# A change to a kernel

A Trainium2 kernel in raw Bass. Each change is traced through the code before it is run; then its result is given, and at the end why.

## The inputs

From the reference program:

~~~python
kernel_name = 'mk_vit_tower_d1_tok_img256_r4_7facf1'
~~~

The reference program's inputs, by name, type and shape:

~~~text
x: float32 [64, 64, 64, 3]
L0_tok_fc0_w: float32 [3, 32]
L0_tok_fc0_b: float32 [32]
L0_tok_sw0: float32 [32, 32, 20, 20]
L0_tok_cw0: float32 [32, 32]
L0_tok_cb0: float32 [32]
L0_tok_sw1: float32 [32, 32, 20, 20]
L0_tok_cw1: float32 [32, 32]
L0_tok_cb1: float32 [32]
L0_tok_sw2: float32 [32, 32, 20, 20]
L0_tok_cw2: float32 [32, 32]
L0_tok_cb2: float32 [32]
L0_tok_sw3: float32 [32, 32, 20, 20]
L0_tok_cw3: float32 [32, 32]
L0_tok_cb3: float32 [32]
L0_tok_fc1_w: float32 [32, 64]
L0_tok_fc1_b: float32 [64]
L0_tok_fc2_w: float32 [64, 1]
L0_tok_fc2_b: float32 [1]
L0_attn_Wq: float32 [64, 64]
L0_attn_bq: float32 [64]
L0_attn_Wk: float32 [64, 64]
L0_attn_bk: float32 [64]
L0_attn_Wv: float32 [64, 64]
L0_attn_bv: float32 [64]
L0_attn_Wo: float32 [64, 64]
L0_attn_bo: float32 [64]
L0_ffn_gate_w: float32 [64, 16]
L0_ffn_gate_b: float32 [16]
L0_ffn_w1: float32 [16, 64, 128]
L0_ffn_b1: float32 [16, 128]
L0_ffn_w2: float32 [16, 128, 64]
L0_ffn_b2: float32 [16, 64]
L0_ffn_gamma: float32 [64]
L0_ffn_beta: float32 [64]
~~~

## The kernel

This version passes the check below. Parts that the changes do not touch are left out, as marked.

~~~python
import numpy as np
import concourse.bass as bass
from concourse import mybir
from contextlib import ExitStack
IMAGES, H, W, C, MODES, LAYERS = 64, 64, 64, 32, 20, 4
GROUPS = 2
GI = IMAGES // GROUPS
WL = W // 2
KH4, KHH = 4, MODES // 4
KHP = 32
SPEC = KHH * MODES * 2
MIXN = 10
MIXS = KHH * MODES // MIXN
MF = MIXN * 2 * GI
F1F = 64
TOK, D, E, F = IMAGES * H, 64, 16, 128
CH = 1024
# ... lines 18 to 24 stand in the diff
assert GROUPS <= 2
def dft_constants():
    k, w, h = np.arange(MODES), np.arange(W), np.arange(H)
# ... lines 28 to 46 left out
def token_tower(nc, x, dft, mix_w, conv_w, conv_b, fc0_w, fc1_w, fc1_b, fc2_w, fc2_b, h_dram):
    f32 = mybir.dt.float32
    ALU, ACT, AX = mybir.AluOpType, mybir.ActivationFunctionType, mybir.AxisListType
    ds = bass.ds
    with ExitStack() as ctx:
        def sb(name, shape, dt=f32):
            return ctx.enter_context(nc.sbuf_tensor(name, shape, dt))
        def sem(name):
            return ctx.enter_context(nc.semaphore(name))
        stored_b = sb("stored_b", [128, GI, 1024])
        spec = sb("spec", [128, KHH * MODES, 2, GI])
        mix_slot = [sb(f"mix_slot{u}", [128, MIXN, 128]) for u in range(2)]
# ... lines 59 to 66 left out
        ident, fwd_w = consts[:, 384:512], consts[:, 512:552]
# ... lines 68 to 71 left out
        xt_sb = sb("xt_sb", [97, 128])
# ... lines 73 to 87 stand in the diff
        ld_mix = [sem(f"ld_mix{u}") for u in range(2)]
        pe_xt, pe_x, pe_bt, pe_y, pe_s = sem("pe_xt"), sem("pe_x"), sem("pe_bt"), sem("pe_y"), sem("pe_s")
        pe_tt, pe_u, pe_mix, pe_fc1, pe_fc2 = sem("pe_tt"), sem("pe_u"), sem("pe_mix"), sem("pe_fc1"), sem("pe_fc2")
        act_pix, act_b, act_mix, act_g = sem("act_pix"), sem("act_b"), sem("act_mix"), sem("act_g")
# ... lines 92 to 100 stand in the diff
        block = ctx.enter_context(nc.Block())
# ... lines 102 to 108 left out
        @block.sync
        def _(sp):
            for s in counted:
# ... lines 112 to 118 stand in the diff
                sp.dma_start(x_in[u][:, :], x[ds(g * GI + i, 1)].rearrange("b p f -> p (b f)")).then_inc(ld_x[u], 16)
            def load_mix(s, u, free):
                after(sp, pe_mix, free)
                sp.dma_start(mix_slot[u][:, :, :].rearrange("p m o -> p (m o)"),
                             mix_w[ds(s, 1)].rearrange("s p f -> p (s f)")).then_inc(ld_mix[u], 16)
            with sp.Fori(0, GROUPS) as g:
# ... lines 125 to 129 left out
                steps = LAYERS * MIXS
                load_mix(0, 0, g * (steps - 1))
                load_mix(1, 1, g * steps)
# ... lines 133 to 143 stand in the diff
            gp.memset(xt_sb[:, :], 1.0).then_inc(init_done, 1)
            with gp.Fori(0, GROUPS) as g:
                with gp.Fori(0, LAYERS) as layer:
                    base = (g * LAYERS + layer) * GI
                    steps = (g * LAYERS + layer + 1) * (MIXS // 2)
# ... lines 149 to 151 left out
                    def stage(i, u, reads):
                        if reads is not None:
                            after(gp, pe_x, reads)
                        gp.sem_inc(passed, 1)
                        gp.tensor_copy(stage_b[u][:, :, :].rearrange("p a b -> p (a b)"),
                                       stored_b[:, ds(i, 1), :].rearrange("p a b -> p (a b)")).then_inc(pool_st, 1)
                        gp.tensor_copy(stage_t[u][:, :, :].rearrange("p a b -> p (a b)"),
                                       spec[:, :, :, ds(i, 1)].rearrange("p a b c -> p (a b c)")).then_inc(pool_st, 1)
# ... lines 160 to 166 left out
        def _(pe):
            mm = pe.matmul
# ... lines 169 to 171 left out
            def transpose_pixels(n):
                after(pe, act_pix, n + 1)
                for b in range(8):
                    src = pix[:, b, :, :].rearrange("p c w -> p (c w)")
# ... lines 176 to 195 left out
            def inverse_w(v):
                after(pe, dve_tt, v + 1)
                after(pe, dve_u, v)
                t = tt_sb[:, :, :].rearrange("p k o -> p (k o)")
                mm(u_ps[:, 0, :], inv_w, t[:, 0:512], start=True, stop=True)
                mm(u_ps[:, 1, 0:128], inv_w, t[:, 512:640], start=True, stop=True).then_inc(pe_u, 1)
# ... lines 202 to 210 left out
            def transpose_x(m, u, lds, n_before):
                pe.wait_ge(ld_x[u], lds)
                after(pe, act_b, n_before)
                pe.transpose(t_ps[0:96, 0, 0:128], x_in[u][:, :], ident).then_inc(pe_xt, 1)
# ... lines 215 to 219 left out
            def mix(g, layer):
                gl = g * LAYERS + layer
                after(pe, dve_s, gl * GI + GI)
# ... lines 223 to 236 stand in the diff
                after(pe, act_mix, done)
            with pe.Fori(0, GROUPS) as g:
# ... lines 239 to 254 left out
                with pe.Fori(0, LAYERS - 1) as layer:
                    mix(g, layer)
                    v0, n0, f0 = (g * LAYERS + layer) * GI, nb + (layer + 1) * GI, (g * LAYERS + layer + 1) * GI
# ... lines 258 to 272 left out
                mix(g, LAYERS - 1)
# ... lines 274 to 316 stand in the diff
            pix_f = pix[:, :, :, :].rearrange("p a c w -> p (a c w)")
            x_f = x_ps.rearrange("p a b -> p (a b)")
            t_f = t_ps.rearrange("p a b -> p (a b)")
            def to_pixels(n, func):
                after(act, pe_x, n + 1)
                after(act, pe_bt, n)
                act.activation(pix_f, x_f, func).then_inc(act_pix, 1)
            def store_b(n, dst):
                after(act, pe_bt, n + 1)
                act.activation(dst, t_f, ACT.Copy).then_inc(act_b, 1)
            with act.Fori(0, GROUPS) as g:
# ... lines 328 to 335 left out
                def mix_evac(layer):
# ... lines 337 to 344 stand in the diff
                        after(act, pe_y, (g * LAYERS + layer + 1) * GI + i)
# ... lines 346 to 349 left out
                def head(m):
                    for c in range(4):
                        after(act, pe_fc1, m * 4 + c + 1)
                        after(act, pe_fc2, m * 4 + c - 1 if c >= 2 else m * 4)
                        act.activation(g_sb[:, c % 2, :], y_ps[:, c % 2, :], ACT.Gelu, bias=fc1b_sb[:, :]).then_inc(act_g, 1)
# ... lines 355 to 363 left out
        def _(dve):
            dve.memset(u_ps, 0.0).then_inc(init_done, 1)
            dve.wait_ge(ld_const, 16 * (NCONST - 1))
            dve.tensor_scalar(convb_sb[:, :], convb_raw[:, :], float(H * W) ** 0.5, None, ALU.mult).then_inc(dve_cb, 1)
# ... lines 368 to 374 left out
            def turn_u(v, n):
                after(dve, pe_u, v + 1)
                after(dve, pe_x, n)
                src = u_ps.rearrange("p a (k o) -> p o (a k)", o=C)
                dve.transpose(u_sb[:, :, :, :].rearrange("p b o w -> p o b w"), src).then_inc(dve_u, 1)
            def turn_y(f):
                after(dve, pe_y, f + 1)
                after(dve, pe_s, f)
                src = y_ps.rearrange("p a (b c w) -> p c (a b) w", b=4, w=4)
                dve.transpose(y_sb[:, :, :].rearrange("p k c -> p c k"), src).then_inc(dve_y, 1)
            def keep_spec(f, i):
                after(dve, pe_s, f + 1)
                dve.tensor_copy(spec[:, :, :, ds(i, 1)].rearrange("p a b c -> p (a b c)"), s_ps).then_inc(dve_s, 1)
            with dve.Fori(0, GROUPS) as g:
                nb = g * (LAYERS + 1) * GI
                def copy_xt(m, n):
                    after(dve, pe_xt, m + 1)
                    after(dve, pe_x, n)
                    dve.tensor_copy(xt_sb[0:96, :], t_ps[0:96, 0, 0:128]).then_inc(dve_xt, 1)
# ... lines 394 to 403 left out
                def mix_evac(layer):
# ... lines 405 to 412 stand in the diff
                with dve.Fori(0, LAYERS - 1) as layer:
                    mix_evac(layer)
                    v0, n0, f0 = (g * LAYERS + layer) * GI, nb + (layer + 1) * GI, (g * LAYERS + layer + 1) * GI
# ... lines 416 to 427 left out
                mix_evac(LAYERS - 1)
# ... lines 429 to 449 stand in the diff
    with ExitStack() as ctx:
        def sb(name, shape, dt=f32):
# ... lines 452 to 457 stand in the diff
        tok_n = sb("tok_n", [128, CT, D])
        xt = sb("xt", [D + 1, CH])
        q_t = sb("q_t", [D, CH])
# ... lines 461 to 469 left out
        x_hl = sb("x_hl", [128, CH], f32r)
# ... lines 471 to 477 left out
        oh2 = sb("oh2", [128, CT, E])
# ... lines 479 to 488 stand in the diff
        tok_o = sb("tok_o", [128, CT, D])
# ... lines 490 to 495 stand in the diff
        b1_sb = sb("b1_sb", [128, E])
# ... lines 497 to 500 left out
        w1_h = sb("w1_h", [128, E, F], f32r)
        w1_l = sb("w1_l", [128, E, F], f32r)
        w2_hl = sb("w2_hl", [128, E, 2, D], f32r)
        b2_hl = sb("b2_hl", [2 * E, 2, D], f32r)
        sel = sb("sel", [2 * E, E, 128], f32r)
        bank = ctx.enter_context(nc.psum_tensor("bank", [128, 8, 512], f32))
        ld_attn, ld_moe, ld_tok = sem("ld_attn"), sem("ld_moe"), sem("ld_tok")
        st_out = sem("st_out")
        weights_cut, tail_init = sem("weights_cut"), sem("tail_init")
        t_pe, t_act, t_dve = sem("t_pe"), sem("t_act"), sem("t_dve")
        up_done, relu_done, gated_done = sem("up_done"), sem("relu_done"), sem("gated_done")
# ... lines 512 to 521 stand in the diff
        @block.sync
# ... lines 523 to 532 stand in the diff
                sp.dma_start(whole(dst), src).then_inc(ld_moe, 16)
            def store(c):
# ... lines 535 to 542 stand in the diff
        @block.gpsimd
        def _(gp):
            gp.iota(iota_u[:, :], pattern=[[1, E]], base=0, channel_multiplier=0).then_inc(tail_init, 1)
            gp.wait_ge(ld_moe, 16 * NMOE)
            gp.tensor_copy(whole(sel), whole(sel_raw)).then_inc(weights_cut, 1)
            gp.tensor_copy(b2_hl[:, 0, :], b2_raw[:, :]).then_inc(weights_cut, 1)
            gp.tensor_copy(whole(w1_h), whole(w1_raw)).then_inc(weights_cut, 1)
# ... lines 550 to 552 left out
            gp.tensor_tensor(whole(w1_l), whole(w1_raw), whole(w1_h).bitcast(f32), ALU.subtract).then_inc(weights_cut, 1)
# ... lines 554 to 556 left out
        def _(pe):
            mm = pe.matmul
            pe.wait_ge(ld_attn, 16 * NATTN)
            pe.wait_ge(tail_init, 4)
            with pe.Fori(0, TOK // CH) as c:
                def when(s, k, total):
                    pe.wait_ge(s, c * total + k)
# ... lines 564 to 575 stand in the diff
                                  start=True, stop=True)
                    last.then_inc(t_pe, 1)
                for t in range(CT):
# ... lines 579 to 585 stand in the diff
                    for b in range(2):
                        tk = slice(t * 128 + b * 64, t * 128 + b * 64 + 64)
                        last = mm(bank[b * 64:(b + 1) * 64, 0, t * 64:(t + 1) * 64], q_t[:, tk], k_t[:, tk],
                                  start=True, stop=True, skip_group_check=True)
                last.then_inc(t_pe, 1)
                when(t_dve, PLACE["p"], nd)
# ... lines 592 to 598 stand in the diff
                last.then_inc(t_pe, 1)
                when(t_dve, PLACE["o"], nd)
# ... lines 601 to 603 left out
                last.then_inc(t_pe, 1)
                when(t_dve, PLACE["n2_hl"], nd)
                for t in range(CT):
                    last = pe.transpose(bank[:, t // 4, cols(t)],
# ... lines 608 to 614 stand in the diff
                last.then_inc(t_pe, 1)
                when(t_dve, PLACE["g"], nd)
                for t in range(CT):
                    last = pe.transpose(bank[0:2 * E, 4 + t // 4, cols(t)],
                                        gate_hl[:, t, :, :].rearrange("p a e -> p (a e)").bitcast(f32), ident[:, :])
                last.then_inc(t_pe, 1)
                pe.wait_ge(weights_cut, 7)
# ... lines 622 to 636 stand in the diff
                    if e == 0:
                        mm(z, b2_hl[:, :, :].rearrange("p a d -> p (a d)"), gate_t[:, half * HALF:(half + 1) * HALF],
# ... lines 639 to 656 stand in the diff
            act.wait_ge(ld_moe, 16 * NMOE)
            with act.Fori(0, TOK // CH) as c:
                def when(s, k, total):
                    act.wait_ge(s, c * total + k)
                npe, nd, steps = STEPS["pe"], STEPS["dve"], EXPERT_STEPS
                def two(b, parts):
                    return bank[0:parts, b:b + 2, :].rearrange("p b f -> p (b f)")
# ... lines 664 to 703 stand in the diff
                root("var3")
        @block.vector
        def _(dve):
# ... lines 707 to 712 left out
            dve.wait_ge(ld_attn, 16 * NATTN)
            with dve.Fori(0, TOK // CH) as c:
                nd, npe, na, steps = STEPS["dve"], STEPS["pe"], STEPS["act"], EXPERT_STEPS
                count = [0]
                def step(ins, name=None, alone=False, settle=True):
                    count[0] += 1
                    ins.then_inc(t_dve, 1)
                    if name:
                        assert PLACE[name] == count[0], (name, count[0])
                    if settle:
                        dve.wait_ge(t_dve, c * nd + count[0])
                    if alone:
                        dve.sem_inc(tail_passed, 1)
                def when(s, k, total):
                    dve.wait_ge(s, c * total + k)
# ... lines 728 to 731 left out
                def norm(dst, src, k, name=None):
                    step(dve.tensor_reduce(row(0), src, AX.X, ALU.add))
                    step(dve.scalar_tensor_tensor(centred[:, :, :], wide(row(0)), -1.0 / D, src, ALU.mult, ALU.add))
# ... lines 735 to 756 stand in the diff
                for b in range(2):
# ... lines 758 to 772 stand in the diff
                    step(dve.max(top8[:, t, :], logit[:, t, :]), settle=t == CT - 1, alone=t == CT - 1)
# ... lines 774 to 776 left out
                step(dve.tensor_copy(idx_f[:, :, :], idx_u[:, :, :]))
# ... lines 778 to 784 stand in the diff
                step(dve.tensor_tensor(oh1[:, :, :], oh1[:, :, :], wide(row(10), E), ALU.mult))
                step(dve.tensor_tensor(oh2[:, :, :], oh2[:, :, :], wide(row(11), E), ALU.mult))
                step(dve.tensor_tensor(gate[:, :, :], oh1[:, :, :], oh2[:, :, :], ALU.add))
                step(dve.tensor_copy(gate_hl[:, :, 0, :], gate[:, :, :]))
# ... lines 789 to 812 stand in the diff
                step(dve.tensor_tensor(acc2[:, :, :], acc1[:, :, :], gb_sb[:, 0, :].unsqueeze(1).to_broadcast([128, CT, D]), ALU.mult))
                step(dve.tensor_tensor(acc1[:, :, :], acc2[:, :, :], gb_sb[:, 1, :].unsqueeze(1).to_broadcast([128, CT, D]), ALU.add))
# ... lines 815 to 817 left out
def kernel(**inputs):
# ... lines 819 to 824 left out
    tok, at, ff = "L0_tok_", "L0_attn_", "L0_ffn_"
# ... lines 826 to 836 left out
    fc0 = _np.zeros((97, 8, C, 4), f)
    for w in range(WL):
        fc0[3 * w:3 * w + 3, w // 4, :, w % 4] = a[tok + "fc0_w"]
    fc0[96] = a[tok + "fc0_b"][None, :, None]
    fc1 = _np.zeros((C, 4, 2, 2, F1F), f)
    for j in range(2):
# ... lines 843 to 851 stand in the diff
    attn = _np.concatenate([below(wq.T, bq), below(wk.T, bk), below(a[at + "Wv"].T, a[at + "bv"]),
                            below(wq[0:1].T, bq[0:1]), below(wk[0:1].T, bk[0:1]),
                            below(a[at + "Wo"].T, a[at + "bo"])], 1)
    w1 = a[ff + "w1"].transpose(1, 0, 2).reshape(D, E * F)
    w2 = a[ff + "w2"].transpose(1, 0, 2).reshape(F, E * D)
# ... lines 857 to 867 stand in the diff
# ... lines 868 to 873 left out
    h_dram = nc.dram_tensor("h_tokens", (IMAGES, H, W), _mybir.dt.float32, kind="Internal").ap()
# ... lines 875 to 878 left out
~~~

## The check

Each version is built for the chip and then run in the instruction-level simulator with its race detector on. The run must end, and the outputs must be finite and agree with the reference within bounds. A version can fail by a data race, a semaphore race, a deadlock, NaN or inf, wrong values, a read of memory that it has not written, or a refusal by the build. The simulator fills memory that was never written with NaN and refuses most reads of bytes that still belong to an earlier tile.

## Change 1, to the kernel above

~~~diff
--- before.py
+++ after.py
@@ -18,7 +18,7 @@
 CT = CH // 128
 HALF = 512
 EXPERT_STEPS = (CH // HALF) * E
-STEPS = {"pe": 12, "act": 12, "dve": 70}
+STEPS = {"pe": 13, "act": 13, "dve": 70}
 PLACE = {"var1": 5, "n1": 7, "k": 8, "sub": 13, "p0": 17, "p": 18, "o": 19, "h2": 20, "var2": 25,
          "n2_hl": 29, "diff": 39, "g": 58, "var3": 65}
 EPS = 1e-5
@@ -73,15 +73,15 @@
         fc0_sb = sb("fc0_sb", [97, 1024])
         fc1_sb = sb("fc1_sb", [128, 2, 128])
         fc1b_sb = sb("fc1b_sb", [128, 1])
-        fc2_sb = sb("fc2_sb", [128, 2])
-        fc2b_sb = sb("fc2b_sb", [128, 1])
-        h_sb = sb("h_sb", [128, GI, WL])
+        fc2_sb = sb("fc2_sb", [128, 4, 8])
+        fc2b_sb = sb("fc2b_sb", [8, 1])
+        h_row = sb("h_row", [8, 2, 512])
         b_last = y_sb[:, :, :].rearrange("p a b -> p (a b)")
         g_sb = sb("g_sb", [128, 2, 512])
         ps = ctx.enter_context(nc.psum_tensor("ps", [128, 8, 512], f32))
         x_ps, y_ps, u_ps, t_ps = ps[:, 0:2], ps[:, 2:4], ps[:, 4:6], ps[:, 6:8]
         s_ps = ps[:, 2, 0:SPEC]
-        h_ps = ps[:, 5, 128:128 + WL]
+        h_ps = ps[0:8, 0, :]
         ld_const = sem("ld_const")
         init_done = sem("init_done")
         ld_x = [sem(f"ld_x{u}") for u in range(2)]
@@ -92,9 +92,9 @@
         dve_xt, dve_tt, dve_u, dve_y = sem("dve_xt"), sem("dve_tt"), sem("dve_u"), sem("dve_y")
         dve_s, dve_mix, dve_cb, dve_h = sem("dve_s"), sem("dve_mix"), sem("dve_cb"), sem("dve_h")
         pool_st = sem("pool_st")
-        st_h = sem("st_h")
+        st_h = [sem(f"st_h{u}") for u in range(2)]
         counted = [pe_xt, pe_x, pe_bt, pe_y, pe_s, pe_tt, pe_u, pe_mix, pe_fc1, pe_fc2, act_pix, act_b, act_mix, act_g,
-                   dve_xt, dve_tt, dve_u, dve_y, dve_s, dve_mix, dve_cb, dve_h, pool_st, st_h]
+                   dve_xt, dve_tt, dve_u, dve_y, dve_s, dve_mix, dve_cb, dve_h, pool_st, *st_h]
         passed = sem("passed")
         def after(eng, s, n):
             eng.wait_ge(s, n + 1)
@@ -112,7 +112,7 @@
                 sp.sem_inc(s, 1)
             for dst, src in ((consts[:, :], dft), (fc0_sb[:, :], fc0_w), (conv_sb[:, :, :], conv_w),
                              (convb_raw[:, :], conv_b), (fc1_sb[:, :, :], fc1_w), (fc1b_sb[:, :], fc1_b),
-                             (fc2_sb[:, :], fc2_w), (fc2b_sb[:, :], fc2_b.to_broadcast([128, 1]))):
+                             (fc2_sb[:, :, :], fc2_w), (fc2b_sb[:, :], fc2_b.to_broadcast([8, 1]))):
                 sp.dma_start(dst, src).then_inc(ld_const, 16)
             def load_x(g, i, u, free):
                 after(sp, pe_xt, free)
@@ -133,11 +133,14 @@
                 with sp.Fori(0, steps // 2 - 1) as p:
                     for u in range(2):
                         load_mix(p * 2 + 2 + u, u, g * steps + p * 2 + 1 + u)
-                after(sp, dve_h, g * GI + GI)
-                for w_hi in range(2):
-                    sp.dma_start(h_dram[ds(g * GI, GI), :, w_hi * WL:(w_hi + 1) * WL].rearrange("b h w -> h b w"),
-                                 h_sb[w_hi * H:(w_hi + 1) * H, :, :]).then_inc(st_h, 16)
-            after(sp, st_h, 32 * GROUPS)
+                with sp.Fori(0, GI // 2) as p:
+                    for u in range(2):
+                        m = g * GI + p * 2 + u
+                        after(sp, dve_h, m + 1)
+                        sp.dma_start(h_dram[ds(m, 1)].rearrange("m (r c) h -> (m r) (c h)", r=8),
+                                     h_row[:, u, :]).then_inc(st_h[u], 16)
+            for u in range(2):
+                after(sp, st_h[u], 16 * IMAGES // 2)
         @block.gpsimd
         def _(gp):
             gp.memset(tt_sb[:, :, :], 0.0).then_inc(init_done, 1)
@@ -223,14 +226,15 @@
                 after(pe, act_b, (g * (LAYERS + 1) + layer + 1) * GI)
                 pe.sem_inc(passed, 1)
                 with pe.Fori(0, MIXS // 2) as p:
-                    for u, dst in ((0, x_ps), (1, t_ps)):
+                    for u, dst in ((0, (x_ps, y_ps)), (1, (t_ps, u_ps))):
                         done = gl * (MIXS // 2) + p
                         pe.wait_ge(ld_mix[u], done * 16 + 16)
                         after(pe, (dve_mix, act_mix)[u], done)
                         for m in range(MIXN):
                             src = spec[:, ds((p * 2 + u) * MIXN + m, 1), :, :].rearrange("p a r i -> p (a r i)")
-                            o = dst[:, m // 5, (m % 5) * 2 * GI:(m % 5 + 1) * 2 * GI]
-                            last = mm(o, mix_slot[u][:, m, :], src, start=True, stop=True)
+                            for k in range(2):
+                                o = dst[k][0:64].rearrange("p a b -> p (a b)")[:, m * 2 * GI:(m + 1) * 2 * GI]
+                                last = mm(o, mix_slot[u][:, m, k * 64:(k + 1) * 64], src, start=True, stop=True)
                         last.then_inc(pe_mix, 1)
                 done = (gl + 1) * (MIXS // 2)
                 after(pe, dve_mix, done)
@@ -274,43 +278,41 @@
                 v0, n0 = (g * LAYERS + LAYERS - 1) * GI, nb + LAYERS * GI
                 transpose_spec(v0, 0, n0)
                 inverse_w(v0)
-                def head(m, n):
+                def fc1(m, c):
+                    if c >= 2:
+                        after(pe, act_g, m * 4 + c - 1)
+                    mm(y_ps[:, c % 2, :], fc1_sb[:, c % 2, :], b_last[:, (c // 2) * 512:(c // 2 + 1) * 512],
+                       start=True, stop=True).then_inc(pe_fc1, 1)
+                def fc2(m, c):
+                    after(pe, act_g, m * 4 + c + 1)
+                    mm(h_ps, fc2_sb[:, c, :], g_sb[:, c % 2, :], start=c == 0, stop=c == 3).then_inc(pe_fc2, 1)
+                def head(m, n, pixels, between):
                     after(pe, act_b, n + 1)
-                    def fc1(c):
-                        if c >= 2:
-                            after(pe, act_g, m * 4 + c - 1)
-                        mm(y_ps[:, c % 2, :], fc1_sb[:, c % 2, :], b_last[:, (c // 2) * 512:(c // 2 + 1) * 512],
-                           start=True, stop=True).then_inc(pe_fc1, 1)
-                    def fc2(c):
-                        after(pe, act_g, m * 4 + c + 1)
-                        if c == 0:
-                            after(pe, dve_h, m)
-                        for b in range(4):
-                            w = (c // 2) * 16 + b * 4 + (c % 2) * 2
-                            ins = mm(h_ps[:, w:w + 2], g_sb[:, c % 2, b * 128:(b + 1) * 128], fc2_sb[:, :],
-                                     start=True, stop=True, skip_group_check=True)
-                        ins.then_inc(pe_fc2, 1)
-                    fc1(0)
-                    fc1(1)
-                    fc2(0)
-                    fc1(2)
-                    fc2(1)
-                    fc1(3)
-                    fc2(2)
-                    fc2(3)
+                    fc1(m, 0)
+                    fc1(m, 1)
+                    between()
+                    after(pe, act_pix, pixels)
+                    fc2(m, 0)
+                    fc1(m, 2)
+                    fc2(m, 1)
+                    fc1(m, 3)
+                    fc2(m, 2)
+                    fc2(m, 3)
                 def last_pass(i, prev, u, first, last):
-                    v, n, m = v0 + i, n0 + i, g * GI + i
+                    v, n = v0 + i, n0 + i
+                    after(pe, dve_h, g * GI + (0 if prev is None else prev))
                     conv_inverse_h(LAYERS - 1, u, v)
                     if not last:
                         transpose_spec(v + 1, 1 - u, n)
-                    if not first:
-                        head(g * GI + prev, n0 + prev)
-                    if not last:
-                        after(pe, dve_h, m)
-                        inverse_w(v + 1)
+                    next_w = (lambda: None) if last else (lambda: inverse_w(v + 1))
+                    if first:
+                        next_w()
+                    else:
+                        head(g * GI + prev, n0 + prev, n + 1, next_w)
                     transpose_pixels(n)
                 image_loop(pe, last_pass)
-                head(g * GI + GI - 1, n0 + GI - 1)
+                after(pe, dve_h, g * GI + GI - 1)
+                head(g * GI + GI - 1, n0 + GI - 1, n0 + GI, lambda: None)
                 after(pe, dve_h, g * GI + GI)
         @block.scalar
         def _(act):
@@ -337,8 +339,10 @@
                     with act.Fori(0, MIXS // 2) as p:
                         gl = g * LAYERS + layer
                         after(act, pe_mix, gl * MIXS + p * 2 + 2)
-                        dst = spec[:, ds((p * 2 + 1) * MIXN, MIXN), :, :].rearrange("p (b m) r i -> p b (m r i)", b=2)
-                        act.activation(dst, t_ps[:, :, 0:MF // 2], ACT.Copy).then_inc(act_mix, 1)
+                        for k, src in enumerate((t_ps, u_ps)):
+                            dst = spec[k * 64:(k + 1) * 64, ds((p * 2 + 1) * MIXN, MIXN), :, :].rearrange("p m r i -> p (m r i)")
+                            last = act.activation(dst, src[0:64].rearrange("p a b -> p (a b)")[:, 0:MF], ACT.Copy)
+                        last.then_inc(act_mix, 1)
                 with act.Fori(0, LAYERS - 1) as layer:
                     mix_evac(layer)
                     def layer_pass(i, prev, u, first, last):
@@ -405,8 +409,10 @@
                     gl = g * LAYERS + layer
                     with dve.Fori(0, MIXS // 2) as p:
                         after(dve, pe_mix, gl * MIXS + p * 2 + 1)
-                        dst = spec[:, ds((p * 2) * MIXN, MIXN), :, :].rearrange("p (b m) r i -> p b (m r i)", b=2)
-                        dve.tensor_copy(dst, x_ps[:, :, 0:MF // 2]).then_inc(dve_mix, 1)
+                        for k, src in enumerate((x_ps, y_ps)):
+                            dst = spec[k * 64:(k + 1) * 64, ds((p * 2) * MIXN, MIXN), :, :].rearrange("p m r i -> p (m r i)")
+                            last = dve.tensor_copy(dst, src[0:64].rearrange("p a b -> p (a b)")[:, 0:MF])
+                        last.then_inc(dve_mix, 1)
                     after(dve, dve_mix, (gl + 1) * (MIXS // 2))
                     mode0 = spec[0:C, 0, 0, :]
                     dve.tensor_tensor(mode0, mode0, convb_sb[:, ds(layer, 1)].to_broadcast([C, GI]), ALU.add).then_inc(dve_cb, 1)
@@ -429,21 +435,20 @@
                 v0, n0 = (g * LAYERS + LAYERS - 1) * GI, nb + LAYERS * GI
                 copy_tt(v0)
                 turn_u(v0, n0)
-                after(dve, st_h, g * 32)
-                def keep_h(m, i):
+                def keep_h(m, u):
                     after(dve, pe_fc2, (m + 1) * 4)
-                    dve.tensor_scalar(h_sb[:, ds(i, 1), :].rearrange("p a b -> p (a b)"), h_ps,
-                                      fc2b_sb[:, :], None, ALU.add).then_inc(dve_h, 1)
+                    after(dve, st_h[u], (m - u) * 8)
+                    dve.tensor_scalar(h_row[:, u, :], h_ps, fc2b_sb[:, :], None, ALU.add).then_inc(dve_h, 1)
                 def last_pass(i, prev, u, first, last):
                     if not last:
                         copy_tt(v0 + i + 1)
+                        turn_u(v0 + i + 1, n0 + i + 1)
                     if not first:
-                        keep_h(g * GI + prev, prev)
-                    if not last:
-                        turn_u(v0 + i + 1, n0 + i + 1)
+                        keep_h(g * GI + prev, 1 - u)
                 image_loop(dve, last_pass)
-                keep_h(g * GI + GI - 1, GI - 1)
-def attention_and_experts(nc, h_dram, attn_w, moe_w1, moe_b1, moe_w2, moe_b2, gate_w, gate_b, selector, eye, ln_gb, out):
+                keep_h(g * GI + GI - 1, (GI - 1) % 2)
+def attention_and_experts(nc, h_dram, attn_w, moe_w1, moe_b1, moe_w2, moe_b2, gate_w, gate_b, selector, eye,
+                          column_order, ln_gb, out):
     f32, f32r, u32 = mybir.dt.float32, mybir.dt.float32r, mybir.dt.uint32
     ALU, ACT, AX = mybir.AluOpType, mybir.ActivationFunctionType, mybir.AxisListType
     ds = bass.ds
@@ -452,6 +457,7 @@
             return ctx.enter_context(nc.sbuf_tensor(name, shape, dt))
         def sem(name):
             return ctx.enter_context(nc.semaphore(name))
+        h_in = sb("h_in", [D, CH])
         tok_h = sb("tok_h", [128, CT, D])
         centred = sb("centred", [128, CT, D])
         squares = sb("squares", [128, CT, D])
@@ -479,10 +485,10 @@
         gate = sb("gate", [128, CT, E])
         gate_hl = sb("gate_hl", [128, CT, 2, E], f32r)
         gate_t = sb("gate_t", [2 * E, CH], f32r)
-        relu = [sb(f"relu{u}", [128, HALF]) for u in range(2)]
-        gated = [sb(f"gated{u}", [128, HALF]) for u in range(2)]
-        gated_h = [sb(f"gated_h{u}", [128, HALF], f32r) for u in range(2)]
-        gated_l = [sb(f"gated_l{u}", [128, HALF], f32r) for u in range(2)]
+        relu = [sb(f"relu{u}", [128, HALF]) for u in range(3)]
+        gated = [sb(f"gated{u}", [128, HALF]) for u in range(3)]
+        gated_h = [sb(f"gated_h{u}", [128, HALF], f32r) for u in range(3)]
+        gated_l = [sb(f"gated_l{u}", [128, HALF], f32r) for u in range(3)]
         z_sb = sb("z_sb", [128, CH])
         acc1 = sb("acc1", [128, CT, D])
         acc2 = sb("acc2", [128, CT, D])
@@ -490,6 +496,7 @@
         stat = sb("stat", [128, 14, CT])
         attn_sb = sb("attn_sb", [D + 1, 4 * D + 2])
         ident = sb("ident", [128, 128])
+        order = sb("order", [D, D])
         gate_sb = sb("gate_sb", [128, E])
         gateb_sb = sb("gateb_sb", [128, E])
         gb_sb = sb("gb_sb", [128, 2, D])
@@ -512,10 +519,11 @@
         high_done, low_done, down_done = sem("high_done"), sem("low_done"), sem("down_done")
         counted = [st_out]
         tail_passed = sem("tail_passed")
-        NATTN, NMOE = 3, 7
+        NATTN, NMOE = 4, 7
         moe_loads = ((gate_sb, gate_w), (gateb_sb, gate_b.to_broadcast([128, E])), (b1_sb, moe_b1), (b2_raw, moe_b2),
                      (sel_raw, selector), (w1_raw, moe_w1), (w2_raw, moe_w2))
         block = ctx.enter_context(nc.Block())
+        UP_BANK, GATE_BANK = (0, 1, 6), (2, 3, 7)
         def whole(t):
             names = " ".join("abc"[:len(t.shape) - 1])
             return t[tuple([slice(None)] * len(t.shape))].rearrange(f"p {names} -> p ({names})") if len(t.shape) > 2 else t[:, :]
@@ -523,10 +531,12 @@
         def _(sp):
             for s in counted:
                 sp.sem_inc(s, 1)
-            rows = h_dram.rearrange("b (q h) w -> (b q h) w", q=1).rearrange("(c t p) w -> c p t w", t=CT, p=128)
+            def load(c):
+                sp.dma_start(h_in[:, :].rearrange("w (b h) -> w b h", h=H),
+                             h_dram[ds(c * (CH // H), CH // H)].rearrange("b w h -> w b h")).then_inc(ld_tok, 16)
             out_rows = out.rearrange("b h w -> (b h) w").rearrange("(c t p) w -> c p t w", t=CT, p=128)
-            sp.dma_start(tok_h[:, :, :], rows[0:1].rearrange("c p t w -> p (c t) w")).then_inc(ld_tok, 16)
-            for dst, src in ((ident[:, :], eye), (attn_sb[:, :], attn_w),
+            load(0)
+            for dst, src in ((ident[:, :], eye), (order[:, :], column_order), (attn_sb[:, :], attn_w),
                              (gb_sb[:, :, :], ln_gb.rearrange("(o a) d -> o a d", o=1).to_broadcast([128, 2, D]))):
                 sp.dma_start(dst, src).then_inc(ld_attn, 16)
             for dst, src in moe_loads:
@@ -535,8 +545,8 @@
                 sp.wait_ge(t_dve, STEPS["dve"] * (c + 1))
                 sp.dma_start(out_rows[ds(c, 1)].rearrange("c p t w -> p (c t) w"), tok_o[:, :, :]).then_inc(st_out, 16)
             with sp.Fori(0, TOK // CH - 1) as c:
-                sp.wait_ge(t_dve, c * STEPS["dve"] + PLACE["h2"])
-                sp.dma_start(tok_h[:, :, :], rows[ds(c + 1, 1)].rearrange("c p t w -> p (c t) w")).then_inc(ld_tok, 16)
+                sp.wait_ge(t_pe, c * STEPS["pe"] + 1)
+                load(c + 1)
                 store(c)
             store(TOK // CH - 1)
             sp.wait_ge(st_out, 1 + 16 * (TOK // CH))
@@ -564,12 +574,18 @@
                 nd, na, steps = STEPS["dve"], STEPS["act"], EXPERT_STEPS
                 def cols(t):
                     return slice(t % 4 * 128, t % 4 * 128 + 128)
+                pe.wait_ge(ld_tok, c * 16 + 16)
+                pe.sem_inc(tail_passed, 1)
+                for t in range(CT):
+                    last = mm(bank[:, 4, t * D:(t + 1) * D], h_in[:, t * 128:(t + 1) * 128], order[:, :],
+                              start=True, stop=True, skip_group_check=True)
+                last.then_inc(t_pe, 1)
                 when(t_dve, PLACE["n1"], nd)
                 pe.sem_inc(tail_passed, 1)
                 for t in range(CT):
                     last = pe.transpose(bank[0:D, t // 4, cols(t)], tok_n[:, t, :], ident[:, :])
                 last.then_inc(t_pe, 1)
-                when(t_act, 2, na)
+                when(t_act, 3, na)
                 for j, b in ((0, 2), (1, 4)):
                     for half in range(2):
                         last = mm(bank[0:D, b + half, :], attn_sb[:, j * D:(j + 1) * D], xt[:, half * 512:(half + 1) * 512],
@@ -579,7 +595,7 @@
                     last = mm(bank[:, 6 + t // 4, t % 4 * 66:(t % 4 + 1) * 66], xt[:, t * 128:(t + 1) * 128],
                               attn_sb[:, 2 * D:3 * D + 2], start=True, stop=True, skip_group_check=True)
                 last.then_inc(t_pe, 1)
-                when(t_act, 3, na)
+                when(t_act, 4, na)
                 when(t_dve, PLACE["k"], nd)
                 pe.sem_inc(tail_passed, 1)
                 for t in range(CT):
@@ -592,7 +608,7 @@
                 for t in range(CT):
                     last = pe.transpose(bank[:, 2 + t // 4, cols(t)], prob_bd[:, t, :], ident[:, :])
                 last.then_inc(t_pe, 1)
-                when(t_act, 6, na)
+                when(t_act, 7, na)
                 for t in range(CT):
                     last = mm(bank[0:D, 4 + t // 4, cols(t)], v_sb[:, t, 0:D], prob_t[:, t, :],
                               start=True, stop=True, skip_group_check=True)
@@ -608,7 +624,7 @@
                                         n2_hl[:, t, :, :].rearrange("p a d -> p (a d)").bitcast(f32), ident[:, :])
                 last.then_inc(t_pe, 1)
                 pe.wait_ge(ld_moe, 16 * NMOE)
-                when(t_act, 8, na)
+                when(t_act, 9, na)
                 for t in range(CT):
                     last = mm(bank[:, 2, t * E:(t + 1) * E], x_hl[:, t * 128:(t + 1) * 128].bitcast(f32), gate_sb[:, :],
                               start=True, stop=True, skip_group_check=True)
@@ -622,15 +638,15 @@
                 def up(k):
                     half, e = k // E, k % E
                     toks = slice(half * HALF, (half + 1) * HALF)
-                    if k >= 2:
-                        pe.wait_ge(relu_done, c * steps + k - 1)
-                    mm(bank[:, k % 2, :], w1_h[:, e, :], x_hl[:, toks], start=True, stop=False)
-                    mm(bank[:, k % 2, :], w1_l[:, e, :], x_hl[:, toks], start=False, stop=True)
+                    if k >= 3:
+                        pe.wait_ge(relu_done, c * steps + k - 2)
+                    mm(bank[:, UP_BANK[k % 3], :], w1_h[:, e, :], x_hl[:, toks], start=True, stop=False)
+                    mm(bank[:, UP_BANK[k % 3], :], w1_l[:, e, :], x_hl[:, toks], start=False, stop=True)
                     if k == 0:
-                        when(t_act, 10, na)
-                    if k >= 2:
-                        pe.wait_ge(gated_done, c * steps + k - 1)
-                    mm(bank[:, 2 + k % 2, :], sel[:, e, :], gate_t[:, toks], start=True, stop=True).then_inc(up_done, 1)
+                        when(t_act, 11, na)
+                    if k >= 3:
+                        pe.wait_ge(gated_done, c * steps + k - 2)
+                    mm(bank[:, GATE_BANK[k % 3], :], sel[:, e, :], gate_t[:, toks], start=True, stop=True).then_inc(up_done, 1)
                 def down(k):
                     half, e = k // E, k % E
                     z = bank[:, 4 + half, :]
@@ -639,18 +655,19 @@
                            start=True, stop=False)
                     w2 = w2_hl[:, e, :, :].rearrange("p a d -> p (a d)")
                     pe.wait_ge(high_done, c * steps + k + 1)
-                    mm(z, w2, gated_h[k % 2][:, :], start=False, stop=False)
+                    mm(z, w2, gated_h[k % 3][:, :], start=False, stop=False)
                     pe.wait_ge(low_done, c * steps + k + 1)
-                    mm(z, w2, gated_l[k % 2][:, :], start=False, stop=e == E - 1).then_inc(down_done, 1)
+                    mm(z, w2, gated_l[k % 3][:, :], start=False, stop=e == E - 1).then_inc(down_done, 1)
                 up(0)
                 up(1)
+                up(2)
                 for k in range(steps):
-                    if k + 2 < steps:
-                        up(k + 2)
+                    if k + 3 < steps:
+                        up(k + 3)
                     down(k)
-                when(t_act, 11, na)
-                for t in range(CT):
-                    last = pe.transpose(bank[:, 6 + t // 4, cols(t)], z_sb[:, t * 128:(t + 1) * 128], ident[:, :])
+                when(t_act, 12, na)
+                for t in range(CT):
+                    last = pe.transpose(bank[:, t // 4, cols(t)], z_sb[:, t * 128:(t + 1) * 128], ident[:, :])
                 last.then_inc(t_pe, 1)
         @block.scalar
         def _(act):
@@ -664,40 +681,43 @@
                 def root(name):
                     when(t_dve, PLACE[name], nd)
                     act.activation(stat[:, 4, :], stat[:, 3, :], ACT.Sqrt).then_inc(t_act, 1)
+                when(t_pe, 1, npe)
+                act.activation(whole(tok_h), bank[:, 4, :], ACT.Copy).then_inc(t_act, 1)
                 root("var1")
-                when(t_pe, 1, npe)
+                when(t_pe, 2, npe)
                 act.activation(xt[0:D, :], two(0, D), ACT.Copy).then_inc(t_act, 1)
-                when(t_pe, 2, npe)
+                when(t_pe, 3, npe)
                 act.activation(q_t[:, :], two(2, D), ACT.Copy).then_inc(t_act, 1)
-                when(t_pe, 4, npe)
+                when(t_pe, 5, npe)
                 act.activation(v_sb[:, :, :].rearrange("p (b t) d -> p b (t d)", b=2), bank[:, 6:8, 0:4 * 66],
                                ACT.Copy).then_inc(t_act, 1)
                 when(t_dve, PLACE["sub"], nd)
                 act.activation(whole(score), whole(score), ACT.Exp, scale=float(D) ** -0.5).then_inc(t_act, 1)
-                when(t_pe, 6, npe)
+                when(t_pe, 7, npe)
                 act.activation(whole(prob_t), two(2, 128), ACT.Copy).then_inc(t_act, 1)
                 root("var2")
-                when(t_pe, 9, npe)
+                when(t_pe, 10, npe)
                 act.activation(x_hl[:, :], two(0, 128), ACT.Copy).then_inc(t_act, 1)
                 when(t_dve, PLACE["diff"], nd)
                 act.activation(stat[:, 8, :], stat[:, 7, :], ACT.Exp).then_inc(t_act, 1)
-                when(t_pe, 11, npe)
+                when(t_pe, 12, npe)
                 act.activation(gate_t[:, :], two(4, 2 * E), ACT.Copy).then_inc(t_act, 1)
                 def rectify(k):
                     act.wait_ge(up_done, c * steps + k + 1)
-                    if k >= 2:
-                        act.wait_ge(gated_done, c * steps + k - 1)
-                    act.activation(relu[k % 2][:, :], bank[:, k % 2, :], ACT.Relu,
+                    if k >= 3:
+                        act.wait_ge(gated_done, c * steps + k - 2)
+                    act.activation(relu[k % 3][:, :], bank[:, UP_BANK[k % 3], :], ACT.Relu,
                                    bias=b1_sb[:, k % E:k % E + 1]).then_inc(relu_done, 1)
                 def high(k):
                     act.wait_ge(gated_done, c * steps + k + 1)
-                    if k >= 2:
-                        act.wait_ge(down_done, c * steps + k - 1)
-                    act.activation(gated_h[k % 2][:, :], gated[k % 2][:, :], ACT.Copy).then_inc(high_done, 1)
+                    if k >= 3:
+                        act.wait_ge(down_done, c * steps + k - 2)
+                    act.activation(gated_h[k % 3][:, :], gated[k % 3][:, :], ACT.Copy).then_inc(high_done, 1)
                 rectify(0)
+                rectify(1)
                 for k in range(steps):
-                    if k + 1 < steps:
-                        rectify(k + 1)
+                    if k + 2 < steps:
+                        rectify(k + 2)
                     high(k)
                 act.wait_ge(down_done, c * steps + steps)
                 act.activation(z_sb[:, :], two(4, 128), ACT.Copy).then_inc(t_act, 1)
@@ -735,22 +755,22 @@
                     step(dve.tensor_tensor(squares[:, :, :], centred[:, :, :], centred[:, :, :], ALU.mult))
                     step(dve.tensor_reduce(row(2), squares[:, :, :], AX.X, ALU.add))
                     step(dve.tensor_scalar(row(3), row(2), 1.0 / D, EPS, ALU.mult, ALU.add), f"var{k}")
-                    when(t_act, (1, 7, 12)[k - 1], na)
+                    when(t_act, (2, 8, 13)[k - 1], na)
                     step(dve.reciprocal(row(12), row(4)))
                     step(dve.tensor_tensor(dst, centred[:, :, :], wide(row(12)), ALU.mult), name)
-                dve.wait_ge(ld_tok, c * 16 + 16)
+                when(t_act, 1, na)
                 norm(tok_n[:, :, :], tok_h[:, :, :], 1, "n1")
-                when(t_pe, 3, npe)
+                when(t_pe, 4, npe)
                 step(dve.tensor_copy(k_t[:, :], bank[0:D, 4:6, :].rearrange("p b f -> p (b f)")), "k")
-                when(t_act, 4, na)
+                when(t_act, 5, na)
                 step(dve.tensor_scalar(row(5), v_sb[:, :, D], 0.0, None, ALU.not_equal), settle=False)
                 step(dve.tensor_scalar(row(6), v_sb[:, :, D + 1], 0.0, None, ALU.not_equal))
                 step(dve.tensor_tensor(row(13), row(5), row(6), ALU.mult))
-                when(t_pe, 5, npe)
+                when(t_pe, 6, npe)
                 sc = bank[:, 0, :].rearrange("p (t j) -> p t j", t=CT)
                 step(dve.tensor_reduce(row(6), sc, AX.X, ALU.max))
                 step(dve.tensor_tensor(score[:, :, :], sc, wide(row(6), H), ALU.subtract), "sub")
-                when(t_act, 5, na)
+                when(t_act, 6, na)
                 step(dve.tensor_reduce(row(9), score[:, :, :], AX.X, ALU.add))
                 step(dve.reciprocal(row(10), row(9)))
                 step(dve.tensor_tensor(row(11), row(10), row(13), ALU.mult))
@@ -758,15 +778,15 @@
                     half = slice(b * 64, (b + 1) * 64)
                     step(dve.tensor_tensor(prob_bd[half, :, half], score[half],
                                            row(11)[half].unsqueeze(2).to_broadcast([64, CT, 64]), ALU.mult), ("p0", "p")[b])
-                when(t_pe, 7, npe)
+                when(t_pe, 8, npe)
                 step(dve.tensor_copy(o_t[0:D, :], bank[0:D, 4:6, :].rearrange("p b f -> p (b f)")), "o")
-                when(t_pe, 8, npe)
+                when(t_pe, 9, npe)
                 step(dve.tensor_tensor(tok_h2[:, :, :], tok_h[:, :, :], bank[:, 6, :].rearrange("p (t d) -> p t d", t=CT),
                                        ALU.add), "h2")
                 norm(tok_n2[:, :, :], tok_h2[:, :, :], 2)
                 step(dve.tensor_copy(n2_hl[:, :, 0, :], tok_n2[:, :, :]))
                 step(dve.tensor_tensor(n2_hl[:, :, 1, :], tok_n2[:, :, :], n2_hl[:, :, 0, :].bitcast(f32), ALU.subtract), "n2_hl")
-                when(t_pe, 10, npe)
+                when(t_pe, 11, npe)
                 step(dve.tensor_tensor(logit[:, :, :], bank[:, 2, 0:CT * E].rearrange("p (t e) -> p t e", t=CT),
                                        gateb_sb[:, :].unsqueeze(1).to_broadcast([128, CT, E]), ALU.add), alone=True)
                 for t in range(CT):
@@ -778,7 +798,7 @@
                 iota = iota_f[:, :].unsqueeze(1).to_broadcast([128, CT, E])
                 step(dve.tensor_tensor(oh1[:, :, :], iota, wide(idx_f[:, :, 0], E), ALU.is_equal), settle=False)
                 step(dve.tensor_tensor(oh2[:, :, :], iota, wide(idx_f[:, :, 1], E), ALU.is_equal), settle=False)
-                when(t_act, 9, na)
+                when(t_act, 10, na)
                 step(dve.tensor_scalar(row(9), row(8), 1.0, None, ALU.add))
                 step(dve.reciprocal(row(10), row(9)))
                 step(dve.tensor_tensor(row(11), row(10), row(8), ALU.mult))
@@ -789,24 +809,24 @@
                 step(dve.tensor_tensor(gate_hl[:, :, 1, :], gate[:, :, :], gate_hl[:, :, 0, :].bitcast(f32), ALU.subtract), "g")
                 def weigh(k):
                     dve.wait_ge(relu_done, c * steps + k + 1)
-                    if k >= 2:
-                        dve.wait_ge(high_done, c * steps + k - 1)
-                        dve.wait_ge(low_done, c * steps + k - 1)
-                    dve.tensor_tensor(gated[k % 2][:, :], relu[k % 2][:, :], bank[:, 2 + k % 2, :],
+                    if k >= 3:
+                        dve.wait_ge(high_done, c * steps + k - 2)
+                        dve.wait_ge(low_done, c * steps + k - 2)
+                    dve.tensor_tensor(gated[k % 3][:, :], relu[k % 3][:, :], bank[:, GATE_BANK[k % 3], :],
                                       ALU.mult).then_inc(gated_done, 1)
                 def low(k):
                     dve.wait_ge(high_done, c * steps + k + 1)
-                    if k >= 2:
-                        dve.wait_ge(down_done, c * steps + k - 1)
-                    dve.tensor_tensor(gated_l[k % 2][:, :], gated[k % 2][:, :], gated_h[k % 2][:, :].bitcast(f32),
+                    if k >= 3:
+                        dve.wait_ge(down_done, c * steps + k - 2)
+                    dve.tensor_tensor(gated_l[k % 3][:, :], gated[k % 3][:, :], gated_h[k % 3][:, :].bitcast(f32),
                                       ALU.subtract).then_inc(low_done, 1)
                 weigh(0)
                 for k in range(1, steps):
                     weigh(k)
                     low(k - 1)
                 low(steps - 1)
-                when(t_pe, 12, npe)
-                z = bank[:, 6:8, :].rearrange("p b (t a d) -> p (b t) a d", t=4, a=2)
+                when(t_pe, 13, npe)
+                z = bank[:, 0:2, :].rearrange("p b (t a d) -> p (b t) a d", t=4, a=2)
                 step(dve.tensor_tensor(acc1[:, :, :], tok_n2[:, :, :], z[:, :, 0, :], ALU.add))
                 step(dve.tensor_tensor(acc2[:, :, :], acc1[:, :, :], z[:, :, 1, :], ALU.add))
                 norm(acc1[:, :, :], acc2[:, :, :], 3)
@@ -843,9 +863,10 @@
         for q in range(2):
             fc1[:, 2 * j + q, j, q, :] = a[tok + "fc1_w"]
     fc1b = _np.concatenate([a[tok + "fc1_b"]] * 2).reshape(128, 1)
-    fc2 = _np.zeros((2, F1F, 2), f)
+    fc2 = _np.zeros((2, F1F, 4, 4, 2), f)
     for q in range(2):
-        fc2[q, :, q] = a[tok + "fc2_w"][:, 0]
+        for c in range(4):
+            fc2[q, :, c, c, q] = a[tok + "fc2_w"][:, 0]
     def below(w, b):
         return _np.concatenate([w, b.reshape(1, -1)], 0)
     wq, bq, wk, bk = a[at + "Wq"], a[at + "bq"], a[at + "Wk"], a[at + "bk"]
@@ -857,11 +878,12 @@
     sel = _np.tile(_np.eye(E, dtype=f), (2, 1))[:, :, None].repeat(128, 2).reshape(2 * E, E * 128)
     arrays = {
         "x": x, "dft": dft_constants(), "mix_w": mix, "conv_w": conv.reshape(128, LAYERS, 128), "conv_b": convb,
-        "fc0_w": fc0.reshape(97, 1024), "fc1_w": fc1.reshape(128, 2, 128), "fc1_b": fc1b, "fc2_w": fc2.reshape(128, 2),
+        "fc0_w": fc0.reshape(97, 1024), "fc1_w": fc1.reshape(128, 2, 128), "fc1_b": fc1b, "fc2_w": fc2.reshape(128, 4, 8),
         "fc2_b": a[tok + "fc2_b"].reshape(1, 1), "attn_w": attn,
         "moe_w1": _np.concatenate([w1, w1]), "moe_b1": a[ff + "b1"].T, "moe_w2": w2,
         "moe_b2": _np.concatenate([a[ff + "b2"]] * 2), "gate_w": _np.concatenate([a[ff + "gate_w"]] * 2),
         "gate_b": a[ff + "gate_b"].reshape(1, E), "selector": sel, "eye": _np.eye(128, dtype=f),
+        "column_order": _np.eye(D, dtype=f).reshape(2, 2, 4, 4, D).transpose(1, 3, 2, 0, 4).reshape(D, D),
         "ln_gb": _np.stack([a[ff + "gamma"], a[ff + "beta"]]),
     }
     nc = _bacc.Bacc("TRN2", target_bir_lowering=False, num_devices=1)
~~~

### Trace

1. The diff in order:
- STEPS: pe and act go from 12 to 13.
- Tower buffers: `fc2_sb` [128,4,8], `fc2b_sb` [8,1], `h_row` [8,2,512] for `h_sb`; `h_ps` moves from bank 5 to bank 0, partitions 0-7.
- `st_h` becomes two semaphores; SP stores each image.
- PE `mix`: 64-row outputs into x_ps+y_ps (banks 0-3) or t_ps+u_ps (6,7,4,5).
- PE `head`/`last_pass`: fc2 accumulates, `between` runs `inverse_w`, `act_pix` and `dve_h` waits move.
- ACT and DVE `mix_evac`: two copies each; `keep_h` reordered after `turn_u`.
- Tail: `h_in`, `order`, a reorder matmul into bank 4, an ACT copy to `tok_h`, all step numbers plus one.
- Expert pipeline depth 2 to 3 over UP_BANK (0,1,6) and GATE_BANK (2,3,7); z transposes move to banks 0,1.
- Host: `fc2`, `column_order`.

2. Mix shapes. MF = 10*2*32 = 640. For m=0 the columns are 0:64, for m=7 448:512, for m=8 512:576, for m=9 576:640; no output crosses a 512 boundary. `mix_slot[u][:, m, k*64:(k+1)*64]` gives old rows k*64 onward on partitions 0-63, and the evacuation writes `spec[k*64:(k+1)*64]`. Values agree. Both copies name 64 partitions on each side, with fp32, and start at 0 or 64.

3. Does mix now overwrite live y_ps or u_ps? Before it, PE has `after(pe, dve_s, gl * GI + GI)`: the last `keep_spec`, behind every `turn_y` and `turn_u` of that pass on the FIFO VectorE queue. For g=1, the heads' Gelu reads of y_ps were passed by `fc2`'s `act_g` waits. Within the loop, u=0 writes banks 0-3, freed by `dve_mix` at `done`; u=1 writes 4-7, freed by `act_mix`. ACT reads t_ps and u_ps while PE writes x_ps and y_ps, so the banks differ. After the loop both semaphores are awaited.

4. Only the second copy of each evacuation increments. The Trainium skill's PSUM page calls ScalarE and VectorE queues strict FIFO and says an engine-attached update fires on completion, so the second one's completion follows the first's turn. The two copies write disjoint partitions, so neither depends on the other.

5. `turn_u` reads all 1024 columns of u_ps, of which 640:1024 rely on `dve.memset(u_ps, 0.0)`. Mix writes 0:640, exactly the columns `inverse_w` rewrites (512 + 128). The zeros survive.

6. h_ps in bank 0 against x_ps. Pass i starts with `dve_h` at g*GI+prev. At i=1, prev=0: nothing is owed, and no head has run. At i=2, prev=1: head 0 was read. At i=31, prev=30: heads 0..29 were read. Conv then writes x_ps. Before `fc2(m, 0)` comes `after(pe, act_pix, n+1)`, the same count `transpose_pixels(n)` uses, so `to_pixels(n)` has finished reading. The last head waits for `dve_h` at g*GI+31, then `act_pix` at n0+32, which is image n0+31. Between c=0 and c=3, PE writes only banks 2 and 3 besides h_ps, so no other `start` clears bank 0's bits.

7. Can that `act_pix` wait hang? ACT must reach `to_pixels(n)` before it needs fc2 of head(prev). Gelu c=2 waits for fc2 c=0. ACT's `last_pass` body is in lines left out, so its order of `to_pixels` and `head` is not visible; a conv's pe_x precedes the head's pe_fc1 on PE, so `to_pixels` can run first. Nothing printed shows the opposite order.

8. DVE now does `turn_u(i+1)` before `keep_h(prev)`. PE issues fc1(0), fc1(1), then `inverse_w`, which needs only `dve_tt` and the preceding `dve_u`, then fc2. `turn_u`'s `pe_x` wait is for pass i's conv, already issued. No cycle.

9. Stores: image m uses slot m%2, and DVE waits for (m-u)*8. m=0: 0; m=2: 16; m=33: 256, sixteen stores of slot 1. SP ends on 512 each, 32 stores. One DMA per semaphore is in flight, because `keep_h(m+2)` needs store m. The initial +1 comes from `*st_h` in `counted`.

10. Layout. h_row row = c*2+q and column = (b, w_hi, h), stored at row*8 + b*2 + w_hi. Thus the stored index is (c//2, c%2, q, b, w_hi), while true w = w_hi*32 + (c//2)*16 + b*4 + (c%2)*2 + q. `column_order` reshaped (w_hi, c//2, b, (c%2,q)) and transposed (1,3,2,0) has stored rows and true columns. `fc2[q,:,c,c,q]` fills the matching output row and zeros elsewhere. Correct.

11. Tail counts. PE: reorder 1, xt 2, q 3, k 4, v 5, score 6, prob 7, o 8, Wo 9, n2 10, gate 11, gate_t 12, z 13. ACT: tok_h 1, var1 2, xt 3, q 4, v 5, exp 6, prob_t 7, var2 8, x_hl 9, diff 10, gate_t 11, z_sb 12, var3 13. Every printed wait matches. The DVE still has 70.

12. Reorder at chunk c+1 writes bank 4: z was read by ACT step 12, which PE waited for. k's matmul into bank 4 waits for t_act 3, after the tok_h copy. ACT overwrites `tok_h` after that PE step, which is behind `PLACE["g"]`, later than h2's read. `h_in` reloads at t_pe c*13+1. `order` is among the four `NATTN` loads that PE awaits.

13. Expert pipeline. up(3) needs relu_done 1 and gated_done 1, freeing banks 0 and 2; up(31) needs 29 each, for k=28, same slot. `high`, `low` and `weigh` use k-2 likewise. Order: PE up0,1,2,3,down0,up4; ACT rect0,1,2,high0,rect3; DVE weigh0,weigh1,low0,weigh2. low0 needs high0, after rect2, after up2. down0 then runs. At the end, high(31) and low(31) free down(31). No cycle.

14. Banks 6 and 7: Wo's bank 6 was read by h2 before `n2_hl`; bank 7's v by t_act 5. z into banks 0,1 follows t_act 12, after all rectifies; DVE's read precedes the next chunk's n1, which gates PE's next writes there.

15. Space: the tower swaps 4 KiB for 4 KiB plus about 120 bytes. The tail grows by 4 + 8 + 0.25 KiB in its own scope, where the printed tensors stay near 160 KiB.

16. The forecast is a pass. The riskiest access is `fc2` writing bank 0 under x_ps, closed by `after(pe, act_pix, pixels)`; the residual doubt is the unprinted ACT order there.

Verdict before the run: it passes the check (chance of passing: 84 in 100).

### Result

The version passed the check.

## Why change 1 passed

A near version failed with a semaphore race:

~~~text
SemaphoreRace: DVE (I-2447) waits for semaphore $129 st_h >= 33, which can be met by SP (I-200) (incremented it to 33) and also by SP (I-210) (incremented it to 49): on hardware the wait may pass after either.
~~~

From that version to this one:

~~~diff
--- before.py
+++ after.py
@@ -93,7 +93,7 @@
         dve_s, dve_mix, dve_cb, dve_h = sem("dve_s"), sem("dve_mix"), sem("dve_cb"), sem("dve_h")
         pool_st = sem("pool_st")
-        st_h = sem("st_h")
+        st_h = [sem(f"st_h{u}") for u in range(2)]
         counted = [pe_xt, pe_x, pe_bt, pe_y, pe_s, pe_tt, pe_u, pe_mix, pe_fc1, pe_fc2, act_pix, act_b, act_mix, act_g,
-                   dve_xt, dve_tt, dve_u, dve_y, dve_s, dve_mix, dve_cb, dve_h, pool_st, st_h]
+                   dve_xt, dve_tt, dve_u, dve_y, dve_s, dve_mix, dve_cb, dve_h, pool_st, *st_h]
         passed = sem("passed")
         def after(eng, s, n):
@@ -111,5 +111,4 @@
             for s in counted:
                 sp.sem_inc(s, 1)
-            sp.sem_inc(st_h, 16)
             for dst, src in ((consts[:, :], dft), (fc0_sb[:, :], fc0_w), (conv_sb[:, :, :], conv_w),
                              (convb_raw[:, :], conv_b), (fc1_sb[:, :, :], fc1_w), (fc1b_sb[:, :], fc1_b),
@@ -140,6 +139,7 @@
                         after(sp, dve_h, m + 1)
                         sp.dma_start(h_dram[ds(m, 1)].rearrange("m (r c) h -> (m r) (c h)", r=8),
-                                     h_row[:, u, :]).then_inc(st_h, 16)
-            after(sp, st_h, 16 * IMAGES + 16)
+                                     h_row[:, u, :]).then_inc(st_h[u], 16)
+            for u in range(2):
+                after(sp, st_h[u], 16 * IMAGES // 2)
         @block.gpsimd
         def _(gp):
@@ -438,5 +438,5 @@
                 def keep_h(m, u):
                     after(dve, pe_fc2, (m + 1) * 4)
-                    after(dve, st_h, m * 16)
+                    after(dve, st_h[u], (m - u) * 8)
                     dve.tensor_scalar(h_row[:, u, :], h_ps, fc2b_sb[:, :], None, ALU.add).then_inc(dve_h, 1)
                 def last_pass(i, prev, u, first, last):
~~~

The easiest place to break was the pair of alternating `h_row` slots, whose stores overlap. With one `st_h`, SP adds 1 and then 16, so the count starts at 17; store 0 takes it to 33 and store 1 to 49. `after(dve, st_h, m * 16)` at m = 2 waits for 33, the value in the message, and the increments to 33 and to 49 can both meet it. So 33 does not prove that the store of slot 0 has finished reading `h_row`.

The deciding rule comes from the message and from the Trainium skill's DMA page: a DMA posts its 16 in parts, so a wait that counts only the first of two in flight on one semaphore can be met by parts of the second.

The passing version uses `st_h[u]` and `after(dve, st_h[u], (m - u) * 8)`. Image 2 waits for 17 on slot 0: the initial 1 plus store 0. Store 2, the next on that semaphore, needs `after(sp, dve_h, m + 1)`, which is after `keep_h` of image 2. One store per semaphore is thus outstanding at each wait, and m = 33 waits for 257, the 1 plus sixteen stores. SP ends on 513 for each slot, from 32 stores.

The expert pipeline holds likewise: each slot of three waits on `k - 2`.

The trace in hindsight. Step 9 decided it: it recounted the store semaphores and named the line that keeps one DMA per semaphore in flight, which is what the near run broke. Step 16 ranked `fc2` on bank 0 as riskiest, not this store.

Step 15 is false: "the printed tensors stay near 160 KiB". The tail's printed declarations sum to about 99 KiB per partition; the growth figures of 4, 8 and 0.25 KiB are right.

Step 7 rested on the left-out ACT order of `to_pixels` and the head; the result settles that no deadlock arises there in the simulator. The chip was not run.

To carry over. When a change turns one store into alternating buffers with overlapping DMAs, check for each wait on a DMA semaphore that every increment it does not count is ordered after the wait or after the increments it counts, for example with one semaphore per slot.
